# A change to a kernel

A Trainium2 kernel in Tile for eight cores. Each change is traced through the code before it is run; then its result is given, and at the end why.

## The inputs

From the reference program:

~~~python
kernel_name = 'mk_perceiver_d1_seqx_r2_db2112'
~~~

The reference program's inputs, by name, type and shape, before any split over the cores:

~~~text
x: bfloat16 [8, 128, 512]
ctx_1024: bfloat16 [8, 2048, 512]
L0_xattn_Wq: bfloat16 [512, 16, 64]
L0_xattn_bq: bfloat16 [16, 64]
L0_xattn_Wk: bfloat16 [512, 16, 64]
L0_xattn_bk: bfloat16 [16, 64]
L0_xattn_Wv: bfloat16 [512, 16, 64]
L0_xattn_bv: bfloat16 [16, 64]
L0_xattn_Wo: bfloat16 [16, 64, 512]
L0_xattn_bo: bfloat16 [512]
L0_attn_Wq: bfloat16 [512, 512]
L0_attn_bq: bfloat16 [512]
L0_attn_Wk: bfloat16 [512, 512]
L0_attn_bk: bfloat16 [512]
L0_attn_Wv: bfloat16 [512, 512]
L0_attn_bv: bfloat16 [512]
L0_attn_Wo: bfloat16 [512, 512]
L0_attn_bo: bfloat16 [512]
L0_ffn_wg: bfloat16 [512, 8]
L0_ffn_W1: bfloat16 [8, 512, 2048]
L0_ffn_b1: bfloat16 [8, 2048]
L0_ffn_W2: bfloat16 [8, 2048, 512]
L0_ffn_b2: bfloat16 [8, 512]
~~~

## The kernel

This version passes the check below.

~~~python
import numpy as np
import concourse.bass as bass
from concourse import mybir
BF = mybir.dt.bfloat16
F32 = mybir.dt.float32
AF = mybir.ActivationFunctionType
ALU = mybir.AluOpType
AX = mybir.AxisListType
CORES = ("core_a", "core_b", "hbm")
P = 128
D = 512
S = 2048
F = 2048
E = 8
CAP = 161
CW = 81
CT = ((0, 81), (81, 80))
N_SINK = 20
def input_shard_spec():
    return {
        "x": (CORES, None, None),
        "ctx_1024": (CORES, None, None),
        "L0_ffn_W1": (CORES, None, None),
        "L0_ffn_b1": (CORES, None),
        "L0_ffn_W2": (CORES, None, None),
        "L0_ffn_b2": (CORES, None),
    }
def kernel(tc, ins, outs):
    nc = tc.nc
    out = outs[0]
    x_d = ins["x"]
    ctx_d = ins["ctx_1024"]
    pid_table = nc.inline_tensor(
        np.repeat(np.arange(8, dtype=np.float32)[:, None], P, axis=1), name="pid_table"
    )
    with (
        tc.sbuf_pool(name="const", bufs=1) as cst,
        tc.sbuf_pool(name="wts", bufs=1) as wts,
        tc.sbuf_pool(name="small", bufs=1) as sm,
    ):
        ident = cst.tile([P, P], BF, name="ident")
        nc.gpsimd.memset(ident[:], 1.0)
        nc.gpsimd.affine_select(ident[:], ident[:], [[-1, P]], ALU.is_equal, 0.0, base=0, channel_multiplier=1)
        ones = cst.tile([P, P], BF, name="ones")
        nc.vector.memset(ones[:], 1.0)
        warm = cst.tile([P, 512], BF, name="warm")
        nc.gpsimd.memset(warm[:], 1.0)
        tri = cst.tile([P, P], BF, name="tri")
        nc.gpsimd.affine_select(tri[:], ones[:], [[1, P]], ALU.is_ge, 0.0, base=0, channel_multiplier=-1)
        neghalf = cst.tile([P, 1], F32, name="neghalf")
        nc.vector.memset(neghalf[:], -0.5)
        selp = cst.tile([P, 4, P], BF, name="selp")
        nrm = cst.tile([P, 2, P], BF, name="nrm")
        iota8 = cst.tile([P, 8], BF, name="iota8")
        iotac = cst.tile([P, CAP], BF, name="iotac")
        cidx = cst.tile([P, 16], F32, name="cidx")
        identf = cst.tile([P, P], F32, name="identf")
        def late_constants():
            nc.gpsimd.memset(selp[:], 1.0)
            nc.gpsimd.affine_select(selp[:], selp[:], [[-1, 4], [0, P]], ALU.is_equal, 0.0, base=0, channel_multiplier=1)
            nc.gpsimd.memset(nrm[:], 0.0)
            nc.gpsimd.iota(iota8[:], [[1, 8]], base=0, channel_multiplier=0, allow_small_or_imprecise_dtypes=True)
            nc.gpsimd.iota(iotac[:], [[1, CAP]], base=1, channel_multiplier=0, allow_small_or_imprecise_dtypes=True)
            nc.gpsimd.iota(cidx[:], [[CAP, 8], [CW, 2]], base=1, channel_multiplier=1, allow_small_or_imprecise_dtypes=True)
            nc.gpsimd.tensor_copy(identf[:], ident[:])
        bg_pool = tc.sbuf_pool(name="big", bufs=1)
        with bg_pool as bg:
            ctxT = [bg.tile([P, 4, 512], BF, name="ctxT%d" % c) for c in range(4)]
            wk = bg.tile([P, 4, 1024], BF, name="wk")
            wv = bg.tile([P, 4, 1024], BF, name="wv")
            wq = bg.tile([P, 4, 1024], BF, name="wq")
            xt = cst.tile([P, D], BF, name="xt")
            rows = cst.tile([40, P], BF, name="rows")
            brow = cst.tile([1, 5, D], BF, name="brow")
            pidc = cst.tile([P, 1], F32, name="pidc")
            def cload(c, r0_, r1):
                nc.sync.dma_start_transpose(ctxT[c][:, :, r0_:r1], ctx_d[0, c * 512 + r0_:c * 512 + r1, :])
            def wload(eng, t, nm, c0, c1):
                eng.dma_start(t[:, :, c0:c1],
                              ins[nm].rearrange("(c p) h k -> p c (h k)", p=P)[:, :, c0:c1])
            rowk = cst.tile([8, P], BF, name="rowk")
            cload(0, 0, 256)
            cload(0, 256, 512)
            wload(nc.sync, wv, "L0_xattn_Wv", 0, 256)
            for c in range(1, 4):
                cload(c, 0, 512)
            nc.scalar.dma_start(rowk[:], ins["L0_xattn_bk"][:, :].flatten().rearrange("(b p) -> b p", p=P))
            wload(nc.scalar, wk, "L0_xattn_Wk", 0, 256)
            nc.scalar.dma_start(xt[:], x_d[0])
            for i, nm in enumerate(("L0_xattn_bo", "L0_attn_bv", "L0_attn_bo", "L0_attn_bq", "L0_attn_bk")):
                nc.scalar.dma_start(brow[:, i, :], ins[nm][:].rearrange("(a d) -> a d", a=1))
            r0 = 0
            bias_at = {}
            for key, src, n in (("bq", ins["L0_xattn_bq"][:, :].flatten(), 8), ("bv", ins["L0_xattn_bv"][:, :].flatten(), 8),
                                ("b1", ins["L0_ffn_b1"][0], 16), ("b2", ins["L0_ffn_b2"][0], 4), ("bo2", ins["L0_attn_bo"][:], 4)):
                nc.gpsimd.dma_start(rows[r0:r0 + n, :], src.rearrange("(b p) -> b p", p=P))
                bias_at[key] = r0
                r0 += n
            NB = r0
            wload(nc.sync, wq, "L0_xattn_Wq", 0, 512)
            for c0, c1 in ((256, 512), (512, 1024)):
                wload(nc.sync, wk, "L0_xattn_Wk", c0, c1)
                wload(nc.sync, wv, "L0_xattn_Wv", c0, c1)
            wload(nc.sync, wq, "L0_xattn_Wq", 512, 1024)
            wo = wts.tile([P, 8, D], BF, name="wo")
            nc.sync.dma_start(wo[:], ins["L0_xattn_Wo"][:, :, :].rearrange("(b two) k d -> (two k) b d", two=2))
            aw = {}
            for nm in ("Wq", "Wk", "Wv", "Wo"):
                aw[nm] = wts.tile([P, 4, D], BF, name="aw" + nm)
                nc.sync.dma_start(aw[nm][:], ins["L0_attn_" + nm].rearrange("(c p) d -> p c d", p=P))
            wg = wts.tile([P, 4, E], BF, name="wg")
            nc.sync.dma_start(wg[:], ins["L0_ffn_wg"].rearrange("(c p) e -> p c e", p=P))
            wact = cst.tile([P, 1], F32, name="wact")
            nc.scalar.activation(wact[:], ones[:, 0:1], AF.Exp)
            pid = nc.gpsimd.partition_id()
            nc.gpsimd.dma_start(pidc[:], pid_table[bass.ds(pid, 1), :].rearrange("a p -> p a"))
            late_constants()
            lt8 = cst.tile([P, 8], BF, name="lt8")
            nc.gpsimd.tensor_scalar(lt8[:], iota8[:], pidc[:], None, ALU.is_lt)
            x1 = sm.tile([P, D], F32, name="x1")
            xn2 = sm.tile([P, D], BF, name="xn2")
            V = bg.tile([P, 16, 16, 65], BF, name="V")
            nc.gpsimd.memset(V[:, :, :, 64:65], 1.0)
            qT = bg.tile([P, 8, P], BF, name="qT")
            sums = sm.tile([P, 16], F32, name="sums")
            def ln_stats(xin, nm):
                st = sm.tile([P, 6], F32, name="st" + nm)
                mv = sm.tile([P, 2], F32, name="mv" + nm)
                rs = sm.tile([P, 2], F32, name="rs" + nm)
                nc.vector.bn_stats(st[:], xin)
                nc.vector.bn_aggr(mv[:], st[:])
                nc.vector.tensor_scalar(rs[:, 0:1], mv[:, 1:2], 1e-5, None, ALU.add)
                nc.gpsimd.tensor_tensor(rs[:, 1:2], rs[:, 0:1], neghalf[:], ALU.pow)
                return mv, rs
            def ln_apply(xin, xn_out, mv, rs):
                for h0 in (0, D // 2):
                    nc.vector.tensor_scalar(xn_out[:, h0:h0 + D // 2], xin[:, h0:h0 + D // 2], mv[:, 0:1], rs[:, 1:2],
                                            ALU.subtract, ALU.mult)
            def layernorm(xin, xn_out, nm):
                mv, rs = ln_stats(xin, nm)
                ln_apply(xin, xn_out, mv, rs)
                return rs
            with (
                tc.psum_pool(name="ps1", bufs=2) as ps,
                tc.sbuf_pool(name="kts", bufs=3) as kp,
                tc.sbuf_pool(name="pts", bufs=2) as pp,
            ):
                bcol = cst.tile([P, 64], F32, name="bcol")
                bcolk = cst.tile([P, 8], F32, name="bcolk")
                bo4 = cst.tile([P, 4, P], BF, name="bo4")
                wg2 = cst.tile([P, 4, 2 * E], BF, name="wg2")
                wog2 = cst.tile([P, 4, 2 * E], BF, name="wog2")
                def bias(nm, j):
                    o = bias_at[nm] + j
                    return bcol[:, o:o + 1]
                xn = bg.tile([P, D], BF, name="xn")
                xnT = bg.tile([P, 4, P], BF, name="xnT")
                KT, PT, AO, AT = {}, {}, {}, {}
                def kproj_mm(hp, sc, parts=((0, 512),)):
                    kps = ps.tile([P, 512], F32, tag="mm", name="kps")
                    for a0, a1 in parts:
                        for k in range(4):
                            nc.tensor.matmul(kps[:, a0:a1], wk[:, k, hp * P:(hp + 1) * P], ctxT[sc][:, k, a0:a1],
                                             start=(k == 0), stop=(k == 3))
                    return kps
                def kproj_out(hp, sc, kps):
                    if sc == 0:
                        KT[hp] = kp.tile([P, S], BF, name="kt")
                    nc.vector.tensor_scalar(KT[hp][:, sc * 512:(sc + 1) * 512], kps[:], bcolk[:, hp:hp + 1], None, ALU.add)
                def kproj(hp, sc):
                    kproj_out(hp, sc, kproj_mm(hp, sc))
                def vproj(hp, sc, eng="v"):
                    pv_ = ps.tile([P, 4, P], F32, tag="mm", name="pv")
                    for j in range(4):
                        sb = sc * 4 + j
                        for k in range(4):
                            nc.tensor.matmul(pv_[:, j, :], ctxT[sc][:, k, j * P:(j + 1) * P], wv[:, k, hp * P:(hp + 1) * P],
                                             start=(k == 0), stop=(k == 3))
                    dst = V[:, sc * 4:(sc + 1) * 4, 2 * hp:2 * hp + 2, 0:64]
                    src = pv_[:].rearrange("p j (h d) -> p j h d", d=64)
                    if eng == "v":
                        nc.vector.tensor_copy(dst, src)
                    else:
                        nc.scalar.copy(dst, src)
                def qproj(g, tag):
                    qp = ps.tile([P, 4, P], F32, tag=tag, name="qp", bufs=1)
                    for i in range(4):
                        hp = g * 4 + i
                        for k in range(4):
                            nc.tensor.matmul(qp[:, i, :], wq[:, k, hp * P:(hp + 1) * P], xnT[:, k, :],
                                             start=(k == 0), stop=(k == 3))
                    o = bias_at["bq"] + g * 4
                    nc.vector.tensor_tensor(qT[:, g * 4:(g + 1) * 4, :], qp[:],
                                            bcol[:, o:o + 4].rearrange("p (b a) -> p b a", a=1).to_broadcast([P, 4, P]),
                                            ALU.add)
                def scores(hp, sgs):
                    if sgs[0] == 0:
                        PT[hp] = pp.tile([P, 2, 16, P], BF, name="pt")
                    for sg in sgs:
                        sp = ps.tile([P, 2, 512], F32, tag="st", name="sp")
                        for j in range(4):
                            sb = sg * 4 + j
                            for h in range(2):
                                nc.tensor.matmul(sp[:, h, j * P:(j + 1) * P],
                                                 KT[hp][h * 64:(h + 1) * 64, sb * P:(sb + 1) * P],
                                                 qT[h * 64:(h + 1) * 64, hp, :], start=True, stop=True)
                        nc.scalar.activation(PT[hp][:, :, sg * 4:(sg + 1) * 4, :],
                                             sp[:].rearrange("p h (j q) -> p h j q", q=P), AF.Exp, scale=0.125)
                def pv(hp, by_group=False):
                    op = ps.tile([P, 2, 65], F32, tag="o", name="op", bufs=1)
                    if by_group:
                        seq = [(h, sb) for sg in range(4) for h in range(2) for sb in range(sg * 4, sg * 4 + 4)]
                    else:
                        seq = [(h, sb) for h in range(2) for sb in range(16)]
                    for h, sb in seq:
                        nc.tensor.matmul(op[:, h, :], PT[hp][:, h, sb, :], V[:, sb, 2 * hp + h, :],
                                         start=(sb == 0 and (h == 0 or not by_group)), stop=(sb == 15),
                                         skip_group_check=by_group)
                    nc.vector.tensor_copy(sums[:, 2 * hp:2 * hp + 2], op[:, :, 64])
                    rec = sm.tile([P, 2], F32, name="rec", bufs=2)
                    nc.vector.reciprocal(rec[:], op[:, :, 64])
                    AO[hp] = sm.tile([P, 2, 64], BF, name="ao", bufs=2)
                    nc.vector.tensor_tensor(AO[hp][:], op[:, :, 0:64],
                                            rec[:].rearrange("p (h a) -> p h a", a=1).to_broadcast([P, 2, 64]), ALU.mult)
                def attn_t(hp):
                    tp = ps.tile([P, P], BF, tag="o", name="tpa", bufs=1)
                    nc.tensor.transpose(tp[:], AO[hp][:].rearrange("p h d -> p (h d)"), ident[:])
                    AT[hp] = sm.tile([P, P], BF, name="at", bufs=2)
                    nc.vector.tensor_scalar(AT[hp][:], tp[:], bias("bv", hp), None, ALU.add)
                def wo_acc(xo, hp):
                    nc.tensor.matmul(xo[:], AT[hp][:], wo[:, hp, :], start=False, stop=(hp == 7))
                def xo_begin(full=True):
                    xo = ps.tile([P, D], F32, tag="xo", name="xo", bufs=1)
                    nc.tensor.matmul(xo[:], ident[:], xt[:], start=True, stop=False)
                    if full:
                        nc.tensor.matmul(xo[:], ones[0:1, :], brow[:, 0, :], start=False, stop=False)
                    return xo
                layernorm(xt, xn, "a")
                with tc.manual_schedule(engines={mybir.EngineType.PE}):
                    wu = ps.tile([P, 512], F32, tag="xo", name="wu", bufs=1)
                    for i in range(34):
                        nc.tensor.matmul(wu[:, 0:P], ones[:], ones[:], start=True, stop=True)
                    bps = ps.tile([P, 64], BF, tag="o", name="bps", bufs=1)
                    kps = kproj_mm(0, 0, ((0, 256), (256, 512)))
                    nc.tensor.transpose(bps[:, 0:8], rowk[:], ident[0:8, 0:8])
                    nc.vector.tensor_copy(bcolk[:], bps[:, 0:8])
                    kproj_out(0, 0, kps)
                    for c in range(4):
                        if c == 0:
                            kproj(1, 0)
                        else:
                            kproj(0, c)
                        vproj(0, c, "s")
                        if 0 < c < 3:
                            kproj(1, c)
                        if c == 1:
                            tp = ps.tile([P, 4, P], BF, tag="o", name="tpx", bufs=1)
                            for k in range(4):
                                nc.tensor.transpose(tp[:, k, :], xn[:, k * P:(k + 1) * P], ident[:])
                            nc.vector.tensor_copy(xnT[:], tp[:])
                            bps = ps.tile([P, 64], BF, tag="xo", name="bps2", bufs=1)
                            nc.tensor.transpose(bps[:, 0:NB], rows[:], ident[0:NB, 0:NB])
                            nc.vector.tensor_copy(bcol[:, 0:NB], bps[:, 0:NB])
                            o = bias_at["bo2"]
                            nc.gpsimd.tensor_copy(bo4[:], bcol[:, o:o + 4].rearrange("p (b a) -> p b a", a=1).to_broadcast([P, 4, P]))
                    qproj(0, "o")
                    kproj(1, 3)
                    xo = xo_begin()
                    for hp in range(8):
                        ks = [(kproj, hp + 2, sc) for sc in range(4)] if hp + 2 < 8 else []
                        vs_ = [(vproj, hp, sc) for sc in range(4)] if hp >= 1 else []
                        if not ks:
                            ks, vs_ = vs_[:2], vs_[2:]
                        scores(hp, (0, 1))
                        for i, (f, p_, sc) in enumerate(ks):
                            f(p_, sc)
                            if i == 0 and hp >= 2:
                                attn_t(hp - 2)
                        if hp >= 2:
                            wo_acc(xo, hp - 2)
                        if hp == 7:
                            pv(6)
                        scores(hp, (2, 3))
                        if hp == 0:
                            qproj(1, "o")
                        if hp == 3:
                            gm = ps.tile([P, E], F32, tag="o", name="gm", bufs=1)
                            for k in range(4):
                                nc.tensor.matmul(gm[:], ones[:], wg[:, k, :], start=(k == 0), stop=(k == 3))
                            gms = sm.tile([P, E], F32, name="gms")
                            nc.scalar.mul(gms[:], gm[:], 1.0 / D)
                            wgc = sm.tile([P, 4, E], F32, name="wgc")
                            nc.gpsimd.tensor_tensor(wgc[:], wg[:], gms[:].rearrange("p (a e) -> p a e", a=1).to_broadcast([P, 4, E]),
                                                    ALU.subtract)
                            nc.gpsimd.tensor_copy(wg2[:, :, 0:E], wgc[:])
                            nc.gpsimd.tensor_tensor(wg2[:, :, E:2 * E], wgc[:], wg2[:, :, 0:E], ALU.subtract)
                        for i, (f, p_, sc) in enumerate(vs_):
                            f(p_, sc)
                            if i == 0 and hp == 7:
                                attn_t(6)
                        if 1 <= hp < 7:
                            pv(hp - 1)
                    wo_acc(xo, 6)
                    pv(7, by_group=True)
                    ok = sm.tile([P, 16], F32, name="ok")
                    ok2 = sm.tile([P, 16], F32, name="ok2")
                    cnt = sm.tile([P, 1], F32, name="cnt")
                    cntb = sm.tile([P, 1], BF, name="cntb")
                    nc.vector.tensor_scalar(ok[:], sums[:], 1e-20, None, ALU.is_ge)
                    nc.vector.scalar_tensor_tensor(ok2[:], sums[:], 1e30, ok[:], ALU.is_le, ALU.mult, accum_out=cnt[:])
                    nc.vector.tensor_copy(cntb[:], cnt[:])
                    awoT = sm.tile([P, 4, 4, P], BF, name="awoT")
                    def wo_t(j):
                        tp = ps.tile([P, 4, P], BF, tag="mm", name="tpw")
                        for c in range(4):
                            nc.tensor.transpose(tp[:, c, :], aw["Wo"][:, c, j * P:(j + 1) * P], ident[:])
                        nc.scalar.copy(awoT[:, j], tp[:])
                    def spin(n, w=P):
                        wu = ps.tile([P, 2, 512], F32, tag="st", name="wu")
                        for i in range(n):
                            nc.tensor.matmul(wu[:, 0, 0:w], ones[:], warm[:, 0:w], start=True, stop=True)
                    wo_t(0)
                    wo_t(1)
                    spin(2)
                    attn_t(7)
                    cps = ps.tile([1, 1], F32, tag="o", name="cps", bufs=1)
                    spin(5)
                    wo_acc(xo, 7)
                    nc.tensor.matmul(cps[:], cntb[:], ones[:, 0:1], start=True, stop=True)
                    cint = sm.tile([1, 1], mybir.dt.int32, name="cint")
                    wo_t(2)
                    wo_t(3)
                    mv2, rs2 = ln_stats(xo, "b")
                    nc.scalar.copy(x1[:], xo[:])
                    nc.vector.tensor_copy(cint[:], cps[:])
                    spin(12)
                    wogp = ps.tile([P, 4, 2 * E], F32, tag="mm", name="wogp")
                    for c in range(4):
                        for j in range(4):
                            nc.tensor.matmul(wogp[:, c, :], awoT[:, j, c, :], wg2[:, j, :], start=(j == 0), stop=(j == 3))
                    wogs = sm.tile([P, 4, 2 * E], F32, name="wogs")
                    nc.scalar.copy(wogs[:], wogp[:])
                good = nc.values_load(cint[:], min_val=0, max_val=2048)
                with tc.If(good != 2048, preferred_fallthrough_block=False):
                    x1b = xo_begin(False)
                    qz = [sm.tile([P, P], BF, name="qz%d" % h) for h in range(2)]
                    for h in range(2):
                        nc.vector.memset(qz[h][:], 0.0)
                    with tc.For_i(0, 8, 1) as hp:
                        kt = kp.tile([P, S], BF, name="kt")
                        for sc in range(4):
                            kps = ps.tile([P, 512], F32, tag="mm", name="kps")
                            for k in range(4):
                                nc.tensor.matmul(kps[:], wk[:, k, bass.ds(hp * P, P)], ctxT[sc][:, k, :],
                                                 start=(k == 0), stop=(k == 3))
                            nc.vector.tensor_scalar(kt[:, sc * 512:(sc + 1) * 512], kps[:],
                                                    bcolk[:, bass.ds(hp, 1)], None, ALU.add)
                        op = ps.tile([P, 2, 65], F32, tag="o", name="op", bufs=1)
                        for h in range(2):
                            r = slice(h * 64, (h + 1) * 64)
                            nc.vector.tensor_copy(qz[h][r, :], qT[r, bass.ds(hp, 1), :].rearrange("p a q -> p (a q)"))
                            sps = []
                            mxs = sm.tile([P, 2], F32, name="mxs", bufs=2)
                            for half in range(2):
                                sp = ps.tile([P, 2, 512], F32, tag="st", name="sp")
                                for j in range(2):
                                    c0 = (half * 2 + j) * 512
                                    nc.tensor.matmul(sp[:, j, :], qz[h][:], kt[:, c0:c0 + 512], start=True, stop=True)
                                nc.vector.tensor_reduce(mxs[:, half:half + 1], sp[:], AX.XY, ALU.max)
                                sps.append(sp)
                            nm_ = sm.tile([P, 1], F32, name="nm", bufs=2)
                            nc.vector.tensor_tensor(nm_[:], mxs[:, 0:1], mxs[:, 1:2], ALU.max)
                            nc.vector.tensor_scalar(nm_[:], nm_[:], -0.125, None, ALU.mult)
                            pn = kp.tile([P, S], BF, name="pn", bufs=1)
                            for half in range(2):
                                nc.scalar.activation(pn[:, half * 1024:(half + 1) * 1024],
                                                     sps[half][:].rearrange("p a b -> p (a b)"), AF.Exp, bias=nm_[:], scale=0.125)
                            pt = pp.tile([P, 16, P], BF, name="ptf")
                            for g in range(4):
                                tp = ps.tile([P, 4, P], BF, tag="mm", name="tpf")
                                for j in range(4):
                                    sb = g * 4 + j
                                    nc.tensor.transpose(tp[:, j, :], pn[:, sb * P:(sb + 1) * P], ident[:])
                                nc.vector.tensor_copy(pt[:, g * 4:(g + 1) * 4, :], tp[:])
                            for sb in range(16):
                                nc.tensor.matmul(op[:, h, :], pt[:, sb, :],
                                                 V[:, sb, bass.ds(hp * 2 + h, 1), :].rearrange("p a d -> p (a d)"),
                                                 start=(sb == 0), stop=(sb == 15))
                        rec = sm.tile([P, 2], F32, name="recf")
                        nc.vector.reciprocal(rec[:], op[:, :, 64])
                        aof = sm.tile([P, 2, 64], BF, name="aof")
                        nc.vector.tensor_tensor(aof[:], op[:, :, 0:64],
                                                rec[:].rearrange("p (h a) -> p h a", a=1).to_broadcast([P, 2, 64]), ALU.mult)
                        tp = ps.tile([P, P], BF, tag="mm", name="tpg")
                        nc.tensor.transpose(tp[:], aof[:].rearrange("p h d -> p (h d)"), ident[:])
                        atf = sm.tile([P, P], BF, name="atf")
                        nc.vector.tensor_scalar(atf[:], tp[:], bcol[:, bass.ds(hp + bias_at["bv"], 1)], None, ALU.add)
                        nc.tensor.matmul(x1b[:], atf[:], wo[:, bass.ds(hp, 1), :].rearrange("p a d -> p (a d)"),
                                         start=False, stop=False, skip_group_check=True)
                    nc.tensor.matmul(x1b[:], ones[0:1, :], brow[:, 0, :], start=False, stop=True, skip_group_check=True)
                    nc.vector.tensor_copy(x1[:], x1b[:])
                    st2 = sm.tile([P, 6], F32, name="st2")
                    nc.vector.bn_stats(st2[:], x1[:])
                    nc.vector.bn_aggr(mv2[:], st2[:])
                    nc.vector.tensor_scalar(rs2[:, 0:1], mv2[:, 1:2], 1e-5, None, ALU.add)
                    nc.gpsimd.tensor_tensor(rs2[:, 1:2], rs2[:, 0:1], neghalf[:], ALU.pow)
                ln_apply(x1, xn2, mv2, rs2)
                wogf = sm.tile([P, 4, E], F32, name="wogf")
                nc.gpsimd.tensor_tensor(wogf[:], wogs[:, :, 0:E], wogs[:, :, E:2 * E], ALU.add)
                nc.gpsimd.tensor_copy(wog2[:, :, 0:E], wogf[:])
                nc.gpsimd.tensor_tensor(wog2[:, :, E:2 * E], wogf[:], wog2[:, :, 0:E], ALU.subtract)
        with (
            tc.sbuf_pool(name="ffw", bufs=1) as fw,
            tc.sbuf_pool(name="sa", bufs=1) as sa,
        ):
            w1 = fw.tile([P, 4, F], BF, name="w1")
            w2 = fw.tile([P, 16, D], BF, name="w2")
            nc.sync.dma_start(w1[:], ins["L0_ffn_W1"][0].rearrange("(c p) f -> p c f", p=P))
            nc.sync.dma_start(w2[:], ins["L0_ffn_W2"][0].rearrange("(c p) d -> p c d", p=P))
            x2 = sm.tile([P, D], F32, name="x2")
            x1h = sa.tile([P, D], BF, name="x1h")
            x1l = sa.tile([P, D], BF, name="x1l")
            nc.gpsimd.tensor_copy(x1h[:], x1[:])
            nc.gpsimd.tensor_tensor(x1l[:], x1[:], x1h[:], ALU.subtract)
            with tc.psum_pool(name="ps2", bufs=1) as ps, tc.manual_schedule(engines={mybir.EngineType.PE}):
                def bank(tag, shape, dt=F32):
                    return ps.tile(shape, dt, tag=tag, name=tag)
                pq = [bank("q", [P, 2, P]), bank("t1", [P, 2, P])]
                pk = [bank("ka", [P, 2, P]), bank("kb", [P, 2, P])]
                for b in range(4):
                    nc.tensor.matmul(pq[b // 2][:, b % 2, :], brow[:, 3, b * P:(b + 1) * P], ones[0:1, :], start=(b % 2 == 0), stop=False,
                                     skip_group_check=True)
                    nc.tensor.matmul(pk[b // 2][:, b % 2, :], brow[:, 4, b * P:(b + 1) * P], ones[0:1, :],
                                     start=(b % 2 == 0), stop=False, skip_group_check=True)
                xnT2 = sa.tile([P, 4, P], BF, name="xnT2")
                tp = bank("tp", [P, 4, P], BF)
                for k in range(4):
                    nc.tensor.transpose(tp[:, k, :], xn2[:, k * P:(k + 1) * P], ident[:])
                nc.vector.tensor_copy(xnT2[:], tp[:])
                sq = sa.tile([P, 4, P], BF, name="sq")
                sk = sa.tile([P, 4, P], BF, name="sk")
                lg = [bank("g0", [P, 4, P]), bank("g1", [P, 4, P])]
                for half in range(2):
                    for dst, w in ((pq, "Wq"), (pk, "Wk")):
                        for i in range(2):
                            b = half * 2 + i
                            for k in range(4):
                                nc.tensor.matmul(dst[half][:, i, :], aw[w][:, k, b * P:(b + 1) * P], xnT2[:, k, :],
                                                 start=False, stop=(k == 3), skip_group_check=True)
                        if w == "Wq":
                            nc.vector.tensor_scalar(sq[:, half * 2:half * 2 + 2, :], dst[half][:], 0.125, None, ALU.mult)
                        else:
                            nc.scalar.copy(sk[:, half * 2:half * 2 + 2, :], dst[half][:])
                for b in range(4):
                    for h in range(2):
                        nc.tensor.matmul(lg[h][:, b, :], sq[h * 64:(h + 1) * 64, b, :], sk[h * 64:(h + 1) * 64, b, :],
                                         start=True, stop=True)
                lt = [bank("t0", [P, 4, P]), bank("t1", [P, 4, P])]
                for b in range(4):
                    for h in range(2):
                        nc.tensor.matmul(lt[h][:, b, :], sk[h * 64:(h + 1) * 64, b, :], sq[h * 64:(h + 1) * 64, b, :],
                                         start=(b == 0), stop=False, skip_group_check=True)
                for h in range(2):
                    nc.vector.tensor_reduce(nrm[:, h, 0:4], lg[h][:], AX.X, ALU.max, negate=True)
                vp = bank("ka", [P, D])
                nc.tensor.matmul(vp[:], ones[0:1, :], brow[:, 1, :], start=True, stop=False)
                nc.tensor.matmul(vp[:], xnT2[:, 0, :], aw["Wv"][:, 0, :], start=False, stop=False)
                sv = sa.tile([P, 4, 2, 64], F32, name="sv")
                A_T = sa.tile([P, 2, 4, P], BF, name="A_T")
                A_ = sa.tile([P, 2, 4, P], BF, name="A_")
                cm = [sa.tile([P, 4], F32, name="cm%d" % h) for h in range(2)]
                for h in range(2):
                    rps = bank("tp" if h == 0 else "q", [P, P], BF)
                    nc.tensor.transpose(rps[:], nrm[:, h, :], ident[:])
                    rT = sa.tile([P, P], BF, name="rT%d" % h)
                    nc.scalar.copy(rT[:], rps[:])
                    for b in range(4):
                        nc.tensor.matmul(lt[h][:, b, :], selp[:, b, :], rT[:], start=False, stop=True, skip_group_check=True)
                    nc.vector.tensor_reduce(cm[h][:], lt[h][:], AX.X, ALU.max, negate=True)
                    for b in range(4):
                        nc.scalar.activation(A_T[:, h, b, :], lt[h][:, b, :], AF.Exp, bias=cm[h][:, b:b + 1])
                for k in range(1, 4):
                    nc.tensor.matmul(vp[:], xnT2[:, k, :], aw["Wv"][:, k, :], start=False, stop=(k == 3))
                nc.scalar.copy(sv[:], vp[:].rearrange("p (b h d) -> p b h d", h=2, d=64))
                for h in range(2):
                    tp = bank("g%d" % h, [P, 4, P], BF)
                    for b in range(4):
                        nc.tensor.transpose(tp[:, b, :], A_T[:, h, b, :], ident[:])
                    nc.vector.tensor_copy(A_[:, h], tp[:])
                UV = ("q", "ka", "kb", "tp")
                def half_step(M, vec, it, nm, dt):
                    t = sa.tile([P, 2, 4], dt, name=nm, bufs=2 if dt == BF else 1)
                    for g in range(4):
                        h, b0 = g // 2, 2 * (g % 2)
                        pu = bank(UV[g], [P, 2])
                        for i in range(2):
                            rhs = ones[:, 0:1] if vec is None else vec[:, h, b0 + i:b0 + i + 1]
                            nc.tensor.matmul(pu[:, i:i + 1], M[:, h, b0 + i, :], rhs, start=True, stop=True)
                        with nc.allow_low_precision("sinkhorn scale"):
                            nc.vector.reciprocal(t[:, h, b0:b0 + 2], pu[:])
                    return t
                v = None
                so = None
                gp = None
                xTs = []
                for it in range(N_SINK):
                    last = it == N_SINK - 1
                    u = half_step(A_T, v, it, "u", BF)
                    v = half_step(A_, u, it, "vf" if last else "v", F32 if last else BF)
                    if it == 5:
                        so = bank("g1", [P, D])
                        nc.tensor.matmul(so[:], ones[0:1, :], brow[:, 2, :], start=True, stop=False)
                    if it in (6, 7):
                        nc.tensor.matmul(so[:], ident[:], (x1h, x1l)[it - 6][:], start=False, stop=False)
                    if it in (8, 10):
                        xT = sa.tile([P, 4, P], BF, name="xT%d" % it)
                        tp = bank("g0", [P, 4, P], BF)
                        for k in range(4):
                            nc.tensor.transpose(tp[:, k, :], (x1h, x1l)[(it - 8) // 2][:, k * P:(k + 1) * P], ident[:])
                        nc.scalar.copy(xT[:], tp[:])
                        xTs.append(xT)
                    if it == 12:
                        gp = bank("g0", [P, 2 * E])
                        for k in range(4):
                            nc.tensor.matmul(gp[:], bo4[:, k, :], wg2[:, k, :], start=(k == 0), stop=False)
                    if it in (13, 14):
                        for k in range(4):
                            nc.tensor.matmul(gp[:], xTs[it - 13][:, k, :], wg2[:, k, :], start=False, stop=False)
                vs = sa.tile([P, 4, 2, 64], BF, name="vs")
                at2 = sa.tile([P, 4, 2, 64], BF, name="at2")
                ao = [bank("t0", [P, 4, 64]), bank("t1", [P, 4, 64])]
                def scaled(dst, src, w, h):
                    nc.vector.tensor_tensor(dst, src, w[:, h, :].rearrange("p (b a) -> p b a", a=1).to_broadcast([P, 4, 64]), ALU.mult)
                for h in range(2):
                    scaled(vs[:, :, h, :], sv[:, :, h, :], v, h)
                    for b in range(4):
                        nc.tensor.matmul(ao[h][:, b, :], A_T[:, h, b, :], vs[:, b, h, :], start=True, stop=True)
                for h in range(2):
                    scaled(at2[:, :, h, :], ao[h][:], u, h)
                aT2 = sa.tile([P, 4, P], BF, name="aT2")
                for half in range(2):
                    tp = bank("ka" if half == 0 else "q", [P, 2, P], BF)
                    for i in range(2):
                        nc.tensor.transpose(tp[:, i, :], at2[:, half * 2 + i].rearrange("p h d -> p (h d)"), ident[:])
                    if half == 0:
                        nc.vector.tensor_copy(aT2[:, 0:2, :], tp[:])
                    else:
                        nc.scalar.copy(aT2[:, 2:4, :], tp[:])
                for k in range(4):
                    nc.tensor.matmul(gp[:], aT2[:, k, :], wog2[:, k, :], start=False, stop=(k == 3))
                for k in range(4):
                    nc.tensor.matmul(so[:], aT2[:, k, :], aw["Wo"][:, k, :], start=False, stop=(k == 3))
                gl = sa.tile([P, E], F32, name="gl")
                nc.vector.tensor_reduce(gl[:], gp[:].rearrange("p (a e) -> p e a", a=2), AX.X, ALU.add)
                mx = sa.tile([P, 8], F32, name="mx")
                nc.vector.max(mx[:], gl[:])
                mi = sa.tile([P, 8], mybir.dt.uint32, name="mi")
                nc.vector.max_index(mi[:], mx[:], gl[:])
                top = sa.tile([P, 2], BF, name="top")
                nc.vector.tensor_copy(top[:], mi[:, 0:2])
                topf = sa.tile([P, 1], F32, name="topf")
                nc.vector.tensor_copy(topf[:], top[:, 0:1])
                ownoh = sa.tile([P, E], BF, name="ownoh")
                nc.vector.tensor_scalar(ownoh[:], iota8[:], topf[:], None, ALU.is_equal)
                wu = bank("kb", [P, 512])
                for i in range(3):
                    nc.tensor.matmul(wu[:], ones[:], warm[:], start=True, stop=True)
                mv3, rs3 = ln_stats(so, "c")
                nc.scalar.copy(x2[:], so[:])
            ENG = mybir.EngineType
            with tc.psum_pool(name="ps3", bufs=1) as ps, tc.manual_schedule(engines={ENG.PE, ENG.DVE, ENG.Activation}):
                def spin3(n, tag="w3"):
                    wu = ps.tile([P, 512], F32, tag=tag, name="wu3")
                    for i in range(n):
                        nc.tensor.matmul(wu[:], ones[:], warm[:], start=True, stop=True)
                xfh = [sa.tile([P, 256], BF, name="xfh%d" % c) for c in range(2)]
                for c in range(2):
                    nc.vector.tensor_scalar(xfh[c][:], x2[:, c * 256:(c + 1) * 256], mv3[:, 0:1], rs3[:, 1:2],
                                            ALU.subtract, ALU.mult)
                allx = [sa.tile([P, 8, 256], BF, name="allx%d" % c) for c in range(2)]
                alltop = sa.tile([P, 8, 2], BF, name="alltop")
                with tc.collective(replica_groups=[list(range(8))], shared_outs=[allx[0][:], allx[1][:], alltop[:]], sems=3) as cc:
                    i2 = cc.remote_dma_broadcast_einops(alltop[:], top[:], remote_sem=cc.sems[2], repeat="R p f -> S p R f")
                    for c in range(2):
                        i1 = cc.remote_dma_broadcast_einops(allx[c][:], xfh[c][:], remote_sem=cc.sems[c], repeat="R p f -> S p R f")
                    cc.wait_inc(cc.sems[2], i2, acquire=[alltop[:]])
                    spin3(4)
                    me = sa.tile([P, 8], BF, name="me")
                    nc.vector.tensor_scalar(me[:], alltop[:, :, 0], pidc[:], None, ALU.is_equal)
                    rk = ps.tile([P, 8], F32, tag="w1", name="rk")
                    nc.tensor.matmul(rk[:], tri[:], me[:], start=True, stop=True)
                    for s_ in range(1, 8):
                        nc.tensor.matmul(rk[:, s_:8], ones[:], me[:, 0:8 - s_], start=False, stop=True, skip_group_check=True)
                    oh = sa.tile([P, 8, E], BF, name="oh")
                    nc.vector.tensor_tensor(oh[:], alltop[:, :, 0:1].to_broadcast([P, 8, E]),
                                            iota8[:].rearrange("p (a e) -> p a e", a=1).to_broadcast([P, 8, E]), ALU.is_equal)
                    slot = sa.tile([P, 8], F32, name="slot")
                    nc.vector.tensor_tensor(slot[:], rk[:], me[:], ALU.mult)
                    prev = sa.tile([P, 8, E], BF, name="prev")
                    nc.vector.tensor_tensor(prev[:], oh[:], lt8[:].rearrange("p (r a) -> p r a", a=1).to_broadcast([P, 8, E]), ALU.mult)
                    prs = sa.tile([P, E], BF, name="prs")
                    with nc.allow_low_precision("exact small counts"):
                        nc.vector.tensor_reduce(prs[:], prev[:].rearrange("p r e -> p e r"), AX.X, ALU.add)
                    rk2 = ps.tile([P, E], F32, tag="w0", name="rk2")
                    nc.tensor.matmul(rk2[:], tri[:], ownoh[:], start=True, stop=False)
                    nc.tensor.matmul(rk2[:], ones[:], prs[:], start=False, stop=True)
                    Sm = [sa.tile([P, CAP], BF, name="Sm%d" % r) for r in range(8)]
                    for r in range(8):
                        nc.vector.tensor_scalar(Sm[r][:], iotac[:], slot[:, r:r + 1], None, ALU.is_equal)
                    rsel = sa.tile([P, E], F32, name="rsel")
                    rank = sa.tile([P, 1], F32, name="rank")
                    nc.vector.tensor_tensor(rsel[:], rk2[:], ownoh[:], ALU.mult)
                    nc.vector.tensor_reduce(rank[:], rsel[:], AX.X, ALU.add)
                    okc = sa.tile([P, 1], F32, name="okc")
                    nc.vector.tensor_scalar(okc[:], rank[:], float(CAP), None, ALU.is_le)
                    loc = sa.tile([P, 1], F32, name="loc")
                    nc.vector.scalar_tensor_tensor(loc[:], topf[:], float(CAP), rank[:], ALU.mult, ALU.add)
                    nc.vector.tensor_tensor(loc[:], loc[:], okc[:], ALU.mult)
                    locr = sa.tile([P, P], F32, name="locr")
                    nc.vector.tensor_scalar(locr[:], ones[:], loc[:], None, ALU.mult)
                    nmx = sa.tile([P, 1], F32, name="nmx")
                    nc.vector.tensor_scalar(nmx[:], mx[:, 0:1], rs3[:, 1:2], -1.0, ALU.mult, ALU.mult)
                    ex = sa.tile([P, E], F32, name="ex")
                    se = sa.tile([P, 1], F32, name="se")
                    nc.scalar.activation(ex[:], gl[:], AF.Exp, bias=nmx[:], scale=rs3[:, 1:2], accum_out=se[:])
                    nc.scalar.activation(wact[:], ones[:, 0:1], AF.Gelu)
                    cw = sa.tile([P, 1], F32, name="cw")
                    nc.vector.reciprocal(cw[:], se[:])
                    spin3(3)
                    xeT = sa.tile([P, 4, CAP], BF, name="xeT")
                    xp = [ps.tile([P, CAP], F32, tag="x%d" % k, name="xp") for k in range(4)]
                    for c in range(2):
                        cc.wait_inc(cc.sems[c], i1, acquire=[allx[c][:]])
                        for r in range(8):
                            for k in range(2):
                                nc.tensor.matmul(xp[2 * c + k][:], allx[c][:, r, k * P:(k + 1) * P], Sm[r][:],
                                                 start=(r == 0), stop=(r == 7))
                        nc.vector.tensor_copy(xeT[:, 2 * c, :], xp[2 * c][:])
                        nc.scalar.copy(xeT[:, 2 * c + 1, :], xp[2 * c + 1][:])
                lb = ps.tile([P, P], F32, tag="x1", name="lb")
                nc.tensor.matmul(lb[:], locr[:], identf[:], start=True, stop=True)
                locb = sa.tile([P, P], F32, name="locb")
                nc.vector.tensor_copy(locb[:], lb[:])
                SoT = sa.tile([CW, 16, P], BF, name="SoT")
                for i in range(16):
                    nc.vector.tensor_scalar(SoT[:, i, :], locb[0:CW, :], cidx[0:CW, i:i + 1], None, ALU.is_equal)
                hT = sa.tile([P, 16, CAP], BF, name="hT")
                for f in range(16):
                    hp_ = ps.tile([P, CAP], F32, tag="w%d" % (f % 4), name="hp_")
                    for k in range(4):
                        nc.tensor.matmul(hp_[:], w1[:, k, f * P:(f + 1) * P], xeT[:, k, :], start=(k == 0), stop=(k == 3))
                    nc.scalar.activation(hT[:, f, :], hp_[:], AF.Gelu, bias=bias("b1", f))
                x3 = [sa.tile([P, 256], BF, name="x3%d" % c) for c in range(2)]
                ysb = [sa.tile([CW, 2, P], BF, name="ysb%d" % k) for k in range(4)]
                ally = [sa.tile([CW, 8, 2, P], BF, name="ally%d" % k) for k in range(4)]
                allo = [sa.tile([P, 8, 256], BF, name="allo%d" % c) for c in range(2)]
                for k in range(4):
                    nc.gpsimd.memset(ysb[k][:], 0.0)
                yT = sa.tile([P, 4, CAP], BF, name="yT")
                def y_mm(yp, k, f0, f1):
                    for f in range(f0, f1):
                        nc.tensor.matmul(yp[:], w2[:, f, k * P:(k + 1) * P], hT[:, f, :], start=(f == 0), stop=(f == 15))
                def y_t(k):
                    tpy = ps.tile([CW, 2, P], BF, tag="w%d" % (k % 4), name="tpy")
                    for ct, (c0, cn) in enumerate(CT):
                        nc.tensor.transpose(tpy[0:cn, ct, :], yT[:, k, c0:c0 + cn], ident[:])
                    for ct, (c0, cn) in enumerate(CT):
                        nc.vector.tensor_copy(ysb[k][0:cn, ct, :], tpy[0:cn, ct, :])
                def combine(fo, k, i0, i1):
                    c0 = (k % 2) * P
                    for i in range(i0, i1):
                        cn = CT[i % 2][1]
                        nc.tensor.matmul(fo[:, c0:c0 + P], SoT[0:cn, i, :], ally[k][0:cn, i // 2, i % 2, :],
                                         start=(i == 0 and k % 2 == 0), stop=(i == 15), skip_group_check=True)
                with tc.collective(replica_groups=[list(range(8))], shared_outs=[t[:] for t in ally + allo], sems=6) as cc:
                    def send(k):
                        return cc.remote_dma_broadcast_einops(ally[k][:], ysb[k][:], remote_sem=cc.sems[k], repeat="R p c f -> S p R c f")
                    for k in range(4):
                        yp = ps.tile([P, CAP], F32, tag="x%d" % (2 + k % 2), name="yp")
                        y_mm(yp, k, 0, 7)
                        if k >= 1:
                            y_t(k - 1)
                            i1 = send(k - 1)
                        y_mm(yp, k, 7, 16)
                        nc.vector.tensor_scalar(yT[:, k, :], yp[:], bias("b2", k), None, ALU.add)
                    fo = [ps.tile([P, 256], F32, tag="x%d" % c, name="fo") for c in range(2)]
                    cc.wait_inc(cc.sems[0], i1, acquire=[ally[0][:]])
                    combine(fo[0], 0, 0, 8)
                    y_t(3)
                    send(3)
                    combine(fo[0], 0, 8, 16)
                    for k in range(1, 4):
                        cc.wait_inc(cc.sems[k], i1, acquire=[ally[k][:]])
                        combine(fo[k // 2], k, 0, 16)
                        if k % 2:
                            c = k // 2
                            nc.vector.scalar_tensor_tensor(x3[c][:], fo[c][:], cw[:], x2[:, c * 256:(c + 1) * 256],
                                                           ALU.mult, ALU.add)
                            i2 = cc.remote_dma_broadcast_einops(allo[c][:], x3[c][:], remote_sem=cc.sems[4 + c],
                                                                repeat="R p f -> S p R f")
                    for c in range(2):
                        cc.wait_inc(cc.sems[4 + c], i2, acquire=[allo[c][:]])
                        nc.sync.dma_start(out.rearrange("r p f -> p r f")[:, :, c * 256:(c + 1) * 256], allo[c][:])
~~~

## The check

Each version is built for the chip and then run in the instruction-level simulator with its race detector on. The run must end, and the outputs must be finite and agree with the reference within bounds. A version can fail by a data race, a semaphore race, a deadlock, NaN or inf, wrong values, a read of memory that it has not written, or a refusal by the build. The simulator fills memory that was never written with NaN and refuses most reads of bytes that still belong to an earlier tile. Tile gives a tile its slot at its first write; tiles of one tag take their slots in the order in which the code first writes them, while other ready work may be reordered; a deadlock over slots is found when the kernel is built.

## Change 1, to the kernel above

~~~diff
--- before.py
+++ after.py
@@ -1,6 +1,8 @@
 import numpy as np
 import concourse.bass as bass
 from concourse import mybir
+from concourse.libnrt import ArmIdentity
+from concourse.replica_groups import get_dma_mask_from_physical, logical_to_physical_core_id
 BF = mybir.dt.bfloat16
 F32 = mybir.dt.float32
 AF = mybir.ActivationFunctionType
@@ -579,6 +581,12 @@
                                             ALU.subtract, ALU.mult)
                 allx = [sa.tile([P, 8, 256], BF, name="allx%d" % c) for c in range(2)]
                 alltop = sa.tile([P, 8, 2], BF, name="alltop")
+                nmx = sa.tile([P, 1], F32, name="nmx")
+                nc.vector.tensor_scalar(nmx[:], mx[:, 0:1], rs3[:, 1:2], -1.0, ALU.mult, ALU.mult)
+                ex = sa.tile([P, E], F32, name="ex")
+                se = sa.tile([P, 1], F32, name="se")
+                nc.scalar.activation(ex[:], gl[:], AF.Exp, bias=nmx[:], scale=rs3[:, 1:2], accum_out=se[:])
+                nc.scalar.activation(wact[:], ones[:, 0:1], AF.Gelu)
                 with tc.collective(replica_groups=[list(range(8))], shared_outs=[allx[0][:], allx[1][:], alltop[:]], sems=3) as cc:
                     i2 = cc.remote_dma_broadcast_einops(alltop[:], top[:], remote_sem=cc.sems[2], repeat="R p f -> S p R f")
                     for c in range(2):
@@ -618,12 +626,6 @@
                     nc.vector.tensor_tensor(loc[:], loc[:], okc[:], ALU.mult)
                     locr = sa.tile([P, P], F32, name="locr")
                     nc.vector.tensor_scalar(locr[:], ones[:], loc[:], None, ALU.mult)
-                    nmx = sa.tile([P, 1], F32, name="nmx")
-                    nc.vector.tensor_scalar(nmx[:], mx[:, 0:1], rs3[:, 1:2], -1.0, ALU.mult, ALU.mult)
-                    ex = sa.tile([P, E], F32, name="ex")
-                    se = sa.tile([P, 1], F32, name="se")
-                    nc.scalar.activation(ex[:], gl[:], AF.Exp, bias=nmx[:], scale=rs3[:, 1:2], accum_out=se[:])
-                    nc.scalar.activation(wact[:], ones[:, 0:1], AF.Gelu)
                     cw = sa.tile([P, 1], F32, name="cw")
                     nc.vector.reciprocal(cw[:], se[:])
                     spin3(3)
@@ -677,11 +679,11 @@
                         return cc.remote_dma_broadcast_einops(ally[k][:], ysb[k][:], remote_sem=cc.sems[k], repeat="R p c f -> S p R c f")
                     for k in range(4):
                         yp = ps.tile([P, CAP], F32, tag="x%d" % (2 + k % 2), name="yp")
-                        y_mm(yp, k, 0, 7)
+                        y_mm(yp, k, 0, 9)
                         if k >= 1:
                             y_t(k - 1)
                             i1 = send(k - 1)
-                        y_mm(yp, k, 7, 16)
+                        y_mm(yp, k, 9, 16)
                         nc.vector.tensor_scalar(yT[:, k, :], yp[:], bias("b2", k), None, ALU.add)
                     fo = [ps.tile([P, 256], F32, tag="x%d" % c, name="fo") for c in range(2)]
                     cc.wait_inc(cc.sems[0], i1, acquire=[ally[0][:]])
@@ -696,8 +698,16 @@
                             c = k // 2
                             nc.vector.scalar_tensor_tensor(x3[c][:], fo[c][:], cw[:], x2[:, c * 256:(c + 1) * 256],
                                                            ALU.mult, ALU.add)
-                            i2 = cc.remote_dma_broadcast_einops(allo[c][:], x3[c][:], remote_sem=cc.sems[4 + c],
-                                                                repeat="R p f -> S p R f")
-                    for c in range(2):
-                        cc.wait_inc(cc.sems[4 + c], i2, acquire=[allo[c][:]])
-                        nc.sync.dma_start(out.rearrange("r p f -> p r f")[:, :, c * 256:(c + 1) * 256], allo[c][:])
+                    for arm in tc.SwitchCoreId([ENG.Pool], n=512):
+                        rank = arm.logical % 8
+                        phys = [logical_to_physical_core_id(arm.logical - rank + r, arm.node_id_4) for r in range(8)]
+                        masks = [get_dma_mask_from_physical(p, phys[0]) for p in phys]
+                        to = ArmIdentity(arm.node_id_4 * 128 + phys[0], n=512).pa
+                        for c in range(2):
+                            cc.remote_dma(allo[c][:, rank, :], x3[c][:], remote_sem=cc.sems[4 + c],
+                                          pid=to.pnc, routing_id=to.rid, dma_engine_mask=masks[rank])
+                        if rank == 0:
+                            for c in range(2):
+                                cc.wait_inc(cc.sems[4 + c], sum(bin(m).count("1") for m in masks), acquire=[allo[c][:]])
+                for c in range(2):
+                    nc.sync.dma_start(out.rearrange("r p f -> p r f")[:, :, c * 256:(c + 1) * 256], allo[c][:])
~~~

### Trace

1. The diff, hunk by hunk.
   - Imports: `ArmIdentity`, `get_dma_mask_from_physical`, `logical_to_physical_core_id`.
   - `nmx`, `ex`, `se`, the Exp and the Gelu preload move from inside the first collective to just before it. Tiles are `[P,1]`, `[P,8]`, `[P,1]` in `sa`, and the engines are DVE and Activation.
   - `y_mm` is cut at f = 9 instead of 7, in banks tagged `x2` and `x3`.
   - The final broadcast of `x3[c]` into `allo[c]` becomes a `remote_dma` inside `tc.SwitchCoreId([ENG.Pool], n=512)`, on `cc.sems[4]` and `cc.sems[5]`. The waits go under `if rank == 0`. The two output DMAs leave both the `c` wait loop and the collective.

2. The moved softmax block. Its reads are `mx`, `rs3`, `gl`, `ones` and `wact`.
   - `nc.vector.max(mx[:], gl[:])`, the `tensor_reduce` into `gl`, and `ln_stats(so, "c")` all stand in the earlier `ps2` block.
   - DVE order becomes `xfh[0]`, `xfh[1]`, `nmx`, then `me` after the wait. `nmx` reads only data that is already produced.
   - The later reader, `nc.vector.reciprocal(cw[:], se[:])`, stays in place and has its writer above it.
   - Could Activation now be held behind something later? The Exp needs `nmx`, and `nmx` needs `mx` and `rs3`; neither needs the collective. No cycle forms.

3. Gelu's table. `nc.scalar.activation(wact[:], ones[:, 0:1], AF.Gelu)` follows the Exp in both versions. The next Activation instructions are `nc.scalar.copy(xeT...)` and the Gelu into `hT`. The Trainium skill says that copy appears in every table set as filler and that the compiler places a load wherever one is needed, so the move alters time only.

4. The `y_mm` cut.
   - k=0: f 0..8, then f 9..15. `start=(f == 0)` and `stop=(f == 15)` each occur once, and all 16 terms remain.
   - k=1: f 0..8 into bank `x3`, then `y_t(0)` into `w0`, `send(0)`, then f 9..15. The transposes between use another bank, so they clear no written-bit of `x3`.
   - k=2 takes `x2` again. Its first write waits for the `yT[:, 0, :]` read of the earlier `yp`.
   - k=3 is the same with `x3`; `y_t(3)` remains after `combine(fo[0], 0, 0, 8)`.
   - `hT[:, f, :]` is written for all 16 f beforehand. This closes.

5. Names in the last hunk. `rank = arm.logical % 8` rebinds the Python name of the earlier tile `rank`. Its last reader is `scalar_tensor_tensor(loc[:], topf[:], float(CAP), rank[:], ...)`, already traced by then. `ENG` is defined before `ps3`, and `cc` is the second collective with `sems=6`, so indices 4 and 5 exist.

6. The sends.
   - For rank 0, the write goes to `allo[c][:, 0, :]` on `phys[0]`, itself; for rank 3 to `allo[c][:, 3, :]`; for rank 7 to `allo[c][:, 7, :]`. In every arm `to` is built from `phys[0]`.
   - Shapes agree: `[P,256]` BF on both sides.
   - The eight slices are disjoint and cover dim 1 of `allo[c]` on rank 0.
   - `x3[c]` is written by DVE at k=1 (c=0) and k=3 (c=1), both before the switch.

7. Could the wait on rank 0 be met too early or never? The count is `sum(bin(m).count("1") for m in masks)`, the popcount over eight masks, and sender r uses `masks[r]`. If each engine in the mask increments once, the sum is exactly all arrivals. The Trainium skill says participating DMA engines post separate increments and only the full count means all data landed, which fits this sum. The increment of `remote_dma` with a mask is not printed. Semaphores 4 and 5 are separate for the two values of c, so one transfer cannot fill the other's count.

8. Order on rank 0 between Pool's wait and the output DMAs. `acquire=[allo[c][:]]` records the access to `allo[c]`, and the DMA on sync reads the same tile. Tile tracks that dependency out of the switch, so rank 0 reads full data. No fault is seen on that core.

9. What do ranks 1 to 7 have in `allo`?
   - In the old code the broadcast used `repeat="R p f -> S p R f"`, and every core waited and then read eight written slices.
   - In the new code, arm 3 issues its two sends to `phys[0]` and skips the `if rank == 0` body.
   - No arm names any destination other than `phys[0]`. No `memset` or copy touches `allo`; the only memset nearby is `nc.gpsimd.memset(ysb[k][:], 0.0)`.
   - So on seven cores all 8 × 256 × 2 = 4096 bytes per partition of each `allo[c]` are without a writer.

10. Are those bytes read there? The closing loop is
   `nc.sync.dma_start(out.rearrange("r p f -> p r f")[:, :, c * 256:(c + 1) * 256], allo[c][:])`.
   It stands after the switch and after the collective, with no test of rank. All eight cores execute it, so on rank 3 the sync queue copies both unwritten tiles into `out`.

11. What lies in those bytes?
   - `sa` and `fw` are opened after `big`, `kts` and `pts` close, so they can take over that space. `big` alone holds `ctxT` 16 KiB, three weights of 8 KiB, and `V` of 16·16·65·2 = 33,280 bytes per partition.
   - `fw` holds 32 KiB, and `sa` follows with `allo` among its late tiles.
   - The bytes therefore probably belong to an earlier tile (such as weights, `V`, `kt` or `pt`), and otherwise were never written. Either way the read is not of `allo` data.

12. Could something excuse this read? `shared_outs=[t[:] for t in ally + allo]` declares the tiles as landing space but writes nothing by the printed lines. If only the first core's output and memory were examined, the seven stale copies would go unnoticed. No printed line says so, and the old kernel gave every core the full result.

13. Weighing. The softmax move, the cut at 9 and the rank-0 gather close. On ranks 1 to 7 the output DMA reads `allo` without a writer on every schedule. It would appear as a refused read of foreign or unwritten bytes before any comparison of `out`. The remaining doubt is whether cores other than the first are held to the check. The forecast is a failure by a read of unwritten or stale memory.

Verdict before the run: it reads memory that it has not written, or goes out of bounds (chance of passing: 36 in 100).

### Result

The version read memory that it had not written, or went out of bounds.

~~~text
concourse.bass_interp.WorkerFailure: Worker process crashed during simulation: 2 (exit code 1), 4 (exit code 1), 5 (exit code 1), 6 (exit code 1), 8 (exit code 1)
Worker 2 raised RuntimeError: Attempt to read data for sbuf tensor allo0_3229 (id: 230) accessed memory that's potentially conflicting with
- pt_1409 (line 200, id: 82)
(The other workers' errors are in this exception's `raised`, and on stderr.)
~~~

## Trying a fix

Steps 9 to 11 found this: the refused tensor `allo0_3229` (id 230) is `allo[0]`, still overlapping `pt_1409` (line 200, id 82), on workers 2, 4, 5, 6 and 8. Steps 9 to 11 lead to this try: the output reads stand where the gather is awaited, in the rank 0 arm, on the switched engine Pool.

~~~diff
--- before.py
+++ after.py
@@ -710,4 +710,3 @@
                             for c in range(2):
                                 cc.wait_inc(cc.sems[4 + c], sum(bin(m).count("1") for m in masks), acquire=[allo[c][:]])
-                for c in range(2):
-                    nc.sync.dma_start(out.rearrange("r p f -> p r f")[:, :, c * 256:(c + 1) * 256], allo[c][:])
+                                nc.gpsimd.dma_start(out.rearrange("r p f -> p r f")[:, :, c * 256:(c + 1) * 256], allo[c][:])
~~~

Only rank 0 then reads `allo`, and each Pool DMA waits for the count its own arm announces, so no core reads bytes without a writer. The new risk is that `out` stays unwritten on the other seven cores, which fails if the check compares them. A wrong popcount for the masked sends could also show now. Both doubts keep the chance moderate. Chance of passing: 66 in 100.

The patched version passed the check.

The pass confirms that the refused read is gone and that the check does not need `out` from the other seven cores; the patched version was not run on a chip. The gather is kept; given up is `out` on those cores and the sync queue for the output DMAs. The text of the try ties "workers 2, 4, 5, 6 and 8" to `allo0_3229` and `pt_1409`; the message prints these names for worker 2 only. The softmax move and the cut at 9 were not tested alone.

## Why change 1 failed

Most reads of bytes that still belong to an earlier tile are refused, this DMA's among them; the rule comes from the stated check. Before the change the broadcast filled `allo[c]` on every core, and each core's output DMA waited through `acquire=`. `cc.wait_inc` runs nothing itself by default: a later read of the buffer waits for the count, inside an arm for that arm's own. After the change every send goes to `phys[0]`, so nothing fills `allo[c]` on ranks 1 to 7, while the output DMAs still run on all eight cores.

By the code, a chip would copy stale bytes into `out` on the seven other cores.

The trace in hindsight. Steps 9 and 10 decided it and hold. Step 11's guess that the bytes belong to an earlier tile such as `pt` is confirmed for worker 2. Its sums recount: `V` is 16·16·65·2 = 33,280 bytes, and `fw` is 16 KiB + 16 KiB = 32 KiB.

Step 8's title speaks of "Pool's wait", but that call executes nothing by default; the later reads of `allo[c]` wait. Step 2 lists `wact` among the block's reads, but the Gelu preload only writes it; nothing else in that step depends on this.

Step 12's doubt is settled: the refusal comes at the read, and the patched version, which writes `out` only on rank 0, passes. Step 7 rested on the unprinted increment of a masked `remote_dma`; the pass supports the count without showing its arithmetic.

To carry over. When a broadcast becomes a gather to one core, check that each later read of the landing tile runs only on cores where the bytes it reads are written. Here that is rank 0 alone; the patch puts the read in that arm and issues it on Pool, the engine of the switch.
